# A change to a kernel

A Trainium2 kernel in raw Bass. Each change is traced through the code before it is run; then its result is given, and at the end why.

## The inputs

From the reference program:

~~~python
kernel_name = 'mk_gnn_resnorm_d2_gnn_r8_1f0eac'
~~~

The reference program's inputs, by name, type and shape:

~~~text
x: float32 [6250, 256]
src: int32 [206250]
dst: int32 [206250]
L0_gnn_Wq: float32 [256, 256]
L0_gnn_Wk: float32 [256, 256]
L0_gnn_Wv: float32 [256, 256]
L0_gnn_O_w: float32 [256, 256]
L0_gnn_O_b: float32 [256]
L0_gnn_ln1_w: float32 [256]
L0_gnn_ln1_b: float32 [256]
L0_gnn_f1_w: float32 [256, 512]
L0_gnn_f1_b: float32 [512]
L0_gnn_f2_w: float32 [512, 256]
L0_gnn_f2_b: float32 [256]
L0_gnn_ln2_w: float32 [256]
L0_gnn_ln2_b: float32 [256]
L0_gnn_gru_w_ih: float32 [256, 768]
L0_gnn_gru_w_hh: float32 [256, 768]
L0_gnn_gru_b_ih: float32 [768]
L0_gnn_gru_b_hh: float32 [768]
L1_gnn_W: float32 [256, 256]
L1_gnn_a: float32 [512]
~~~

## The kernel

This version passes the check below. Parts that the changes do not touch are left out, as marked.

~~~python
from contextlib import ExitStack, contextmanager
import numpy as np
import concourse.bass as bass
from concourse import mybir
F32 = mybir.dt.float32
F32R = mybir.dt.float32r
BF16 = mybir.dt.bfloat16
F16 = mybir.dt.float16
I32 = mybir.dt.int32
ALU = mybir.AluOpType
ACT = mybir.ActivationFunctionType
AX = mybir.AxisListType
P = 128
N_NODES = 6250
N_EDGES = 206250
D = 256
# ... lines 17 to 20 left out
FC = D_FFN // P
TILES = -(-N_NODES // P)
GROUP = 7
GROUPS = TILES // GROUP
HALF = GROUP * P // 2
ROWS = TILES * P
TRASH = ROWS
EROW = 64
SLOTS = 3
EDGE_TILES = -(-(N_EDGES + SLOTS * P) // (EROW * P)) * EROW
EDGES = EDGE_TILES * P
HT = D + 2
# ... lines 33 to 44 left out
class Kit:
# ... lines 46 to 48 left out
    def sb(self, name, shape, dt=F32):
        return self.ctx.enter_context(self.nc.sbuf_tensor(name, shape, dt))
    def ps(self, name, shape, dt=F32):
        return self.ctx.enter_context(self.nc.psum_tensor(name, shape, dt))
    def sem(self, name):
        self.sems.append(self.ctx.enter_context(self.nc.semaphore(name)))
        return self.sems[-1]
# ... lines 56 to 67 left out
def lasting(nc, kit):
    c = {"ident": kit.sb("ident", [P, P]), "half": kit.sb("minus_half", [P, 1]), "flag": kit.sb("edges_irregular", [1, 1], I32),
         "st": kit.sb("s_and_t", [P, TILES, 2])}
    zeroed = kit.sem("ident_zeroed")
    with nc.Block() as block:
        @block.gpsimd
        def _(pool):
            nc.gpsimd.memset(c["ident"][:], 0.0).then_inc(zeroed, 1)
# ... lines 76 to 82 left out
class UpdateWeights:
# ... lines 84 to 89 left out
        self.rows = kit.sb("rows", [P, 6, D])
# ... lines 91 to 94 left out
    def load_first(self, sp):
        sp.dma_start(self.wo[:], split_rows(self.w["O_w"])).then_inc(self.first_in, 16)
        for j, name in enumerate(("O_b", "ln1_w", "ln1_b", "f2_b", "ln2_w", "ln2_b")):
            sp.dma_start(self.rows[:, j, :], self.w[name].partition_broadcast(P)).then_inc(self.first_in, 16)
# ... lines 99 to 106 left out
    def fold(self, nc, dve):
# ... lines 108 to 110 left out
        nc.vector.tensor_tensor(g[:, :, 0:2 * D], g[:, :, 0:2 * D], self.whh[:, :, 0:2 * D], ALU.add).then_inc(self.folded, 1)
        nc.vector.tensor_tensor(self.brz[:], self.bih[:, 0:4], self.bhh[:, 0:4], ALU.add).then_inc(self.folded, 1)
        n = 3
        for k in range(KC):
            for j in range(2):
# ... lines 116 to 118 left out
                nc.vector.tensor_reduce(self.w1[:, k, D + j:D + j + 1], self.junk[:], AX.X, ALU.add).then_inc(self.folded, 1)
# ... lines 120 to 124 left out
def tile_steps(eng, step, delay):
    for T in range(PASS):
        step(T, T % QUAD)
    with eng.Fori(1, LAST_TILE // PASS) as i:
        for u in range(PASS):
            step(PASS * i + u, u % QUAD)
    for T in range(LAST_TILE, TILES + delay):
        step(T, T % QUAD)
def attention_rows(nc, kit, c, w, x, x1_out, parts):
    with ExitStack() as tmp:
        def sb(name, shape, dt=F32):
            return tmp.enter_context(nc.sbuf_tensor(name, shape, dt))
        def ps(name, shape):
            return tmp.enter_context(nc.psum_tensor(name, shape, F32))
# ... lines 139 to 153 left out
        products, reduced, maxed = kit.sem("qk_products_done"), kit.sem("scores_reduced"), kit.sem("scores_maxed")
        shifted, exped = kit.sem("scores_shifted"), kit.sem("scores_exped")
        summed, inverted, probs = kit.sem("probs_summed"), kit.sem("probs_inverted"), kit.sem("probs_ready")
        av_ready, x1_ready = kit.sem("av_products_ready"), kit.sem("x1_ready")
        x1_summed = kit.sem("x1_summed")
        x1_stored = [kit.sem(f"x1_stored{n}") for n in range(QUAD)]
        high, low = kit.sem("x1_high"), kit.sem("x1_low")
        def is_tile(t):
            return not isinstance(t, int) or 0 <= t < TILES
        def free(eng, sem, t, slots):
# ... lines 164 to 170 stand in the diff
            @block.sync
            def _(sp):
                def step(T, u):
                    if is_tile(T):
                        free(sp, xT_in_psum, T, QUAD)
                        sp.dma_start(xt[:, u, :], x[rows(T), :]).then_inc(x_loaded[u], 16)
                    if isinstance(T, int) and T == 0:
                        for j, name in enumerate(("Wq", "Wk", "Wv")):
                            sp.dma_start(wqkv[:, :, j * D:(j + 1) * D], split_rows(w[name])).then_inc(w_loaded, 16)
                tile_steps(sp, step, 0)
            @block.tensor
            def _(pe):
                def step(T, u):
                    if is_tile(T):
                        pe.wait_ge(x_loaded[u], 16 * (T // QUAD) + 16 if isinstance(T, int) else (T - u) * (16 // QUAD) + 16)
                        free(pe, v_ready, T, 2)
                        for k in range(KC):
                            last = nc.tensor.transpose(tpv[:, u % 2, k * P:(k + 1) * P], xt[:, u, k * P:(k + 1) * P],
                                                       c["ident"][:])
                        last.then_inc(xT_in_psum, 1)
                    t, s = T - 1, (u - 1) % 2
                    if is_tile(t):
                        pe.wait_ge(xT_ready, T)
                        if isinstance(T, int) and T == 1:
                            pe.wait_ge(w_loaded, 16 * 3)
                        free(pe, products, t, 2)
                        for k in range(KC):
                            nc.tensor.matmul(pqk[:, s, :], xT[:, s, k * P:(k + 1) * P], wqkv[:, k, 0:2 * D],
                                             start=(k == 0), stop=(k == KC - 1))
                        for k in range(KC):
                            last = nc.tensor.matmul(tpv[:, s, D:2 * D], xT[:, s, k * P:(k + 1) * P], wqkv[:, k, 2 * D:3 * D],
                                                    start=(k == 0), stop=(k == KC - 1))
                        last.then_inc(qkv_in_psum, 1)
                    t, s = T - 4, u % 2
                    if is_tile(t):
                        pe.wait_ge(av_ready, T - 3)
                        free(pe, low, t, 2)
                        for g in range(N_HEADS):
                            last = nc.tensor.matmul(x1_sum[:, s, 0:D], c["ident"][:], av[:, s, g].rearrange("p h d -> p (h d)"),
                                                    start=(g == 0), stop=(g == N_HEADS - 1))
                        last.then_inc(x1_summed, 1)
                tile_steps(pe, step, 4)
            @block.scalar
            def _(act):
                def step(T, u):
                    if is_tile(T):
                        act.wait_ge(xT_in_psum, T + 1)
                        free(act, qkv_in_psum, T, 2)
                        nc.scalar.copy(xT[:, u % 2, :], tpv[:, u % 2, 0:D]).then_inc(xT_ready, 1)
                    if is_tile(T - 2):
                        act.wait_ge(shifted, T - 1)
                        q = (u - 2) % QUAD
                        nc.scalar.activation(sc[:, q], sc[:, q], ACT.Exp, scale=SCORE_SCALE).then_inc(exped, 1)
                    t, q = T - 1, (u - 1) % QUAD
                    if is_tile(t):
                        act.wait_ge(qkv_in_psum, T)
                        free(act, products, t, 2)
                        nc.scalar.copy(keys[:, q % 2, :], pqk[:, q % 2, D:2 * D]).then_inc(k_ready, 1)
                        free(act, av_ready, t, QUAD)
                        nc.scalar.copy(v[:, q, :], tpv[:, q % 2, D:2 * D]).then_inc(v_ready, 1)
                    t, q = T - 5, (u - 1) % QUAD
                    if is_tile(t):
                        act.wait_ge(x1_summed, T - 4)
                        if not isinstance(T, int):
                            act.wait_ge(x1_stored[q], (T - u) * (16 // QUAD) - (16 if u >= 1 else 32))
                        elif t >= QUAD:
                            act.wait_ge(x1_stored[q], 16 * (t // QUAD))
                        nc.scalar.copy(x1[:, q, :], x1_sum[:, q % 2, 0:D]).then_inc(x1_ready, 1)
                        nc.scalar.copy(part(0, t), x1_sum[:, q % 2:q % 2 + 1, 0:D]).then_inc(high, 1)
                        act.wait_ge(x1_ready, T - 4)
                        act.dma_start(x1_out[rows(t), :], x1[:, q, :]).then_inc(x1_stored[q], 16)
# ... lines 242 to 245 left out
            def _(pool):
                def step(T, u):
                    t, q = T - 2, (u - 2) % QUAD
                    if is_tile(t):
                        pool.wait_ge(inverted, T - 1)
                        nc.gpsimd.tensor_tensor(sc[:, q], sc[:, q], rs[:, q % 2].unsqueeze(2).broadcast_to([P, N_HEADS, N_HEADS]),
                                                ALU.mult).then_inc(probs, 1)
                        pool.wait_ge(v_ready, T - 1)
                        pool.wait_ge(probs, T - 1)
                        free(pool, x1_summed, t, 2)
                        p_b = sc[:, q].rearrange("p h g -> p g h").unsqueeze(3).broadcast_to([P, N_HEADS, N_HEADS, D_HEAD])
                        v_b = v[:, q, :].rearrange("p (g d) -> p g d", g=N_HEADS).unsqueeze(2) \
                            .broadcast_to([P, N_HEADS, N_HEADS, D_HEAD])
                        nc.gpsimd.tensor_tensor(av[:, q % 2], p_b, v_b, ALU.mult).then_inc(av_ready, 1)
                tile_steps(pool, step, 2)
            @block.vector
            def _(dve):
                def step(T, u):
                    a, qa, b, qb = T - 1, (u - 1) % QUAD, T - 2, (u - 2) % QUAD
                    if is_tile(a):
                        dve.wait_ge(k_ready, T)
                        q_b = pqk[:, qa % 2, 0:D].rearrange("p (h d) -> p h d", h=N_HEADS).unsqueeze(2) \
                            .broadcast_to([P, N_HEADS, N_HEADS, D_HEAD])
                        k_b = keys[:, qa % 2, :].rearrange("p (h d) -> p h d", h=N_HEADS).unsqueeze(1) \
                            .broadcast_to([P, N_HEADS, N_HEADS, D_HEAD])
                        free(dve, reduced, a, 1)
                        nc.vector.tensor_tensor(prod[:], q_b, k_b, ALU.mult).then_inc(products, 1)
                    if is_tile(b):
                        dve.wait_ge(exped, T - 1)
                        free(dve, probs, b, 2)
                        nc.vector.tensor_reduce(sm[:, qb % 2], sc[:, qb], AX.X, ALU.add).then_inc(summed, 1)
                    if is_tile(a):
                        dve.wait_ge(products, T)
                        free(dve, shifted, a, 2)
                        nc.vector.tensor_reduce(raw[:, qa % 2, 0:N_HEADS * N_HEADS].rearrange("p (h g) -> p h g", h=N_HEADS), prod[:],
                                                AX.X, ALU.add).then_inc(reduced, 1)
                    if is_tile(b):
                        dve.wait_ge(summed, T - 1)
                        nc.vector.reciprocal(rs[:, qb % 2], sm[:, qb % 2]).then_inc(inverted, 1)
                    if is_tile(a):
                        dve.wait_ge(reduced, T)
                        free(dve, shifted, a, 2)
                        scores = raw[:, qa % 2, 0:N_HEADS * N_HEADS].rearrange("p (h g) -> p h g", h=N_HEADS)
                        nc.vector.tensor_reduce(mx[:, qa % 2], scores, AX.X, ALU.max).then_inc(maxed, 1)
                    if is_tile(a):
                        dve.wait_ge(maxed, T)
                        free(dve, av_ready, a, QUAD)
                        nc.vector.tensor_tensor(sc[:, qa], raw[:, qa % 2, 0:N_HEADS * N_HEADS].rearrange("p (h g) -> p h g", h=N_HEADS),
                                                mx[:, qa % 2].unsqueeze(2).broadcast_to([P, N_HEADS, N_HEADS]),
                                                ALU.subtract).then_inc(shifted, 1)
                    t, s = T - 5, (u - 1) % 2
                    if is_tile(t):
                        dve.wait_ge(high, T - 4)
                        nc.vector.tensor_tensor(part(1, t), x1_sum[:, s:s + 1, 0:D], part(0, t), ALU.subtract).then_inc(low, 1)
# ... lines 300 to 305 left out
def hold(eng, sem, value):
    if isinstance(value, int):
        eng.wait_ge(sem, value)
        return
    value = eng.snap(eng.to_reg(value))
    eng.wait_ge(sem, 1)
    eng.wait_ge(sem, value)
# ... lines 313 to 323 left out
def turned(*step):
    return TURNS.index(step) + 1
def update_rows(nc, kit, c, weights, x, x1, agg, xmid_out, table_out):
    with ExitStack() as tmp:
        def sb(name, shape, dt=F32):
            return tmp.enter_context(nc.sbuf_tensor(name, shape, dt))
        def ps(name, shape):
            return tmp.enter_context(nc.psum_tensor(name, shape, F32))
        xt, x1t, agt = (sb(f"u_{s}", [P, GROUP, D]) for s in ("x", "x1", "agg"))
        at, xb, h, h1, hb = (sb(f"u_{s}", [P, GROUP, D]) for s in ("attn", "x_plus_bias", "h", "h1", "h1_plus_bias"))
# ... lines 334 to 364 left out
        with nc.Block() as block:
# ... lines 366 to 377 left out
            def _(pe):
                def turn(g, use, src):
                    pe.wait_ge(tp_out, TP * g + max(0, use - 1))
                    for k in range(KC):
                        last = nc.tensor.transpose(tp[:, use % 2, k * P:(k + 1) * P], src(k), c["ident"][:])
                    last.then_inc(tp_full, 1)
                def rows_matmul(use, lhsT, rhs, chunks, cols):
                    for k in range(chunks):
                        last = nc.tensor.matmul(mo[:, use % 2, 0:cols], lhsT(k), rhs(k), start=(k == 0),
                                                stop=(k == chunks - 1))
                    last.then_inc(mo_full, 1)
                def half_matmul(slot, w, col, src, half):
                    for k in range(KC):
                        last = nc.tensor.matmul(hf[:, slot, 0:HALF], w[:, k, col:col + P],
# ... lines 392 to 394 left out
                def step(g, what, n):
# ... lines 396 to 409 left out
                    elif what == "f1":
                        pe.wait_ge(tp_out, TP * g + turned("h1", 3 if n == 0 else GROUP - 1))
                        first_time(pe, g, weights.rest_in, weights.REST)
                        for m in range(FC):
                            use = n * FC + m
# ... lines 415 to 458 left out
                nc.tensor.matmul(tp[0:1, 0, 0:P], ends[:, 2:3], c["ident"][:], start=True, stop=True).then_inc(st_turned, 1)
            @block.scalar
            def _(act):
                def evacuate(g, what, n, dst):
                    use = turned(what, n) - 1
# ... lines 464 to 470 left out
                def step(g, what, n):
                    if what == "attn":
                        act.wait_ge(mo_full, MO * g)
                        evacuate(g, what, n, tT[:, :, n * P:(n + 1) * P])
                    elif what in ("h1", "h2"):
                        act.wait_ge(o_ready, GQ * g)
                        evacuate(g, what, n, hT[:, :, n * P:(n + 1) * P])
                    elif what == "f1":
                        first_time(act, g, weights.rest_in, weights.REST)
                        for m in range(FC):
                            use = n * FC + m
                            act.wait_ge(hf_full, HF * g + use + 1)
                            nc.scalar.activation(gT[:, m, n * HALF:(n + 1) * HALF], hf[:, use % 4, 0:HALF], ACT.Relu,
                                                 bias=weights.f1_b[:, m:m + 1]).then_inc(relued, 1)
                    elif what == "gates":
                        half, m = n // KC, n % KC
                        first_time(act, g, weights.folded, weights.FOLDED)
                        if n >= 1:
                            new_gate(g, n - 1)
                        for slot, dst in ((0, rT), (1, zT)):
                            act.wait_ge(hf_full, HF * g + 2 * FC + 4 * n + slot + 1)
                            nc.scalar.activation(dst[:, m, half * HALF:(half + 1) * HALF], hf[:, slot, 0:HALF], ACT.Sigmoid,
                                                 bias=weights.brz[:, slot * KC + m:slot * KC + m + 1]).then_inc(gates, 1)
                    elif what == "gru":
                        evacuate(g, what, n, bk[:, n, :].rearrange("p (k c) -> p k c", k=KC))
                    elif what == "xmid":
                        evacuate(g, what, n, tT[:, :, n * P:(n + 1) * P])
                        if n == 1:
                            new_gate(g, GQ - 1)
                    elif what == "table":
                        act.wait_ge(mo_full, MO * g + 2 * GROUP + n + 1)
                        act.wait_ge(stored[1], 16 * g)
                        act.wait_ge(st_kept, g)
                        nc.scalar.copy(ht[:, n, :], mo[:, (2 * GROUP + n) % 2, 0:HT]).then_inc(ht_ready, 1)
# ... lines 505 to 638 left out
        def sb(what, shape, dt=F32):
            return tmp.enter_context(nc.sbuf_tensor(f"{name}_{what}", shape, dt))
        self.weighted, self.cols = weighted, HT if weighted else D
# ... lines 642 to 644 left out
        self.rows, self.old, self.recv = sb("rows", [P, self.cols]), sb("old", [P, self.cols]), sb("recv", [P, HT])
# ... lines 646 to 650 left out
        self.sums = bank
# ... lines 652 to 708 left out
        nc.gpsimd.indirect_dma_start(out, bass.IndirectOffsetOnAxis(ap=k.to[:, 0:1], axis=0), k.old[:], None) \
# ... lines 710 to 759 left out
def final_rows(nc, kit, c, xmid, sums, out):
    with ExitStack() as tmp:
        def sb(name, shape, dt=F32):
            return tmp.enter_context(nc.sbuf_tensor(name, shape, dt))
# ... lines 764 to 769 left out
        clamped, inverted, divided, summed, stats_ready, mean_ready, var_ready, rstd_ready, ready = (
            kit.sem("f_" + s) for s in ("clamped", "inverted", "divided", "summed", "stats", "mean", "var", "rstd", "ready"))
        with nc.Block() as block:
# ... lines 773 to 800 left out
            def _(dve):
                flag = dve.value_load(c["flag"][0:1, 0:1], min_val=0, max_val=1)
                with dve.If(flag == 1):
# ... lines 804 to 807 left out
                    with dve.Fori(0, GROUPS) as g:
                        for n in range(GROUP):
# ... lines 810 to 826 left out
                            nc.vector.tensor_scalar(ve[:, n:n + 1], mv[:, n, 1:2], EPS, None, ALU.add).then_inc(var_ready, 1)
# ... lines 828 to 830 left out
WINDOW = 8
WINDOWS = ROWS // WINDOW
WPT = P // WINDOW
RPW = SLOTS * P // EROW
WCHUNK = WINDOWS // GROUP
KEYS = TILES * WINDOW
# ... lines 837 to 840 left out
def prepare_edges(nc, kit, c, dst, pairs):
    c["lo"], c["key"] = kit.sb("edge_lo", [P, SLOTS, WINDOWS], F16), kit.sb("edge_key", [P, SLOTS, WINDOWS], F16)
    with ExitStack() as tmp:
        def sb(name, shape, dt=F32):
            return tmp.enter_context(nc.sbuf_tensor(name, shape, dt))
        cols = GROUP * SLOTS * P
# ... lines 847 to 851 left out
        cnt, row0, span = sb("e_count", [1, WINDOWS + 1]), sb("e_row0", [1, WINDOWS]), sb("e_span", [1, WINDOWS])
# ... lines 853 to 860 left out
        pc = tmp.enter_context(nc.psum_tensor("e_counts", [P, 2, 512], F32))
        pr = tmp.enter_context(nc.psum_tensor("e_small", [P, 512], F32))
        pf = tmp.enter_context(nc.psum_tensor("e_falls_sum", [P, 512], F32))
        pt = tmp.enter_context(nc.psum_tensor("e_turned", [P, 2, 512], F32))
        loaded, consts = kit.sem("e_loaded"), kit.sem("e_consts")
        firsts_ready, compared, counted = kit.sem("e_firsts_ready"), kit.sem("e_compared"), kit.sem("e_counted")
        step, fall_ready, row0_ready = kit.sem("e_step"), kit.sem("e_fall_ready"), kit.sem("e_row0_ready")
        small, idx_ready = kit.sem("e_small_ready"), kit.sem("e_idx_ready")
        fetched = [kit.pool_dma_sem(f"e_fetched{t}") for t in range(GROUP)]
        keys_ready, turned, kept = kit.sem("e_keys_ready"), kit.sem("e_turned_ready"), kit.sem("e_kept")
        half = (WINDOWS + 1) // 2 + 1
        parts = [(0, half), (half, WINDOWS + 1)]
        with nc.Block() as block:
# ... lines 874 to 878 left out
            def _(pool):
                nc.gpsimd.iota(bounds[:], [[WINDOW, WINDOWS + 1]], base=0, channel_multiplier=0,
                               allow_small_or_imprecise_dtypes=True).then_inc(consts, 1)
                nc.gpsimd.iota(steps[:], [[1, RPW]], base=0, channel_multiplier=0,
                               allow_small_or_imprecise_dtypes=True).then_inc(consts, 1)
                nc.gpsimd.iota(first_node[:], [[WINDOW * WCHUNK, GROUP]], base=0, channel_multiplier=WINDOW,
                               allow_small_or_imprecise_dtypes=True).then_inc(consts, 1)
                nc.gpsimd.memset(ones[:], 1.0).then_inc(consts, 1)
                nc.gpsimd.memset(onesb[:], 1.0).then_inc(consts, 1)
# ... lines 888 to 894 left out
            def _(dve):
                n = 0
                def link(ins):
                    nonlocal n
                    n += 1
                    ins.then_inc(step, 1)
                    dve.wait_ge(step, n)
                dve.wait_ge(consts, 5)
# ... lines 903 to 912 left out
                nc.vector.tensor_scalar(row0[:], cnt[:, 0:WINDOWS], 1.0, 0.0, ALU.subtract, ALU.max).then_inc(row0_ready, 1)
# ... lines 914 to 921 left out
                nc.vector.tensor_reduce(fall[:], falls[:], AX.X, ALU.add).then_inc(fall_ready, 1)
                link(nc.vector.tensor_tensor(span[:], cnt[:, 1:WINDOWS + 1], row0[:], ALU.subtract))
                dve.wait_ge(counted, LINES + 1)
                real = -(-N_NODES // WINDOW)
                link(nc.vector.tensor_scalar(span[:, 0:real], span[:, 0:real], float(RPW), None, ALU.is_gt))
                link(nc.vector.tensor_reduce(bad[:, 0:1], span[:, 0:real], AX.X, ALU.add))
                link(nc.vector.tensor_tensor(bad[:, 1:2], bad[:, 0:1], pf[0:1, 0:1], ALU.add))
                link(nc.vector.tensor_scalar(bad[:, 2:3], bad[:, 1:2], 1.0, None, ALU.min))
                nc.vector.tensor_copy(c["flag"][:], bad[:, 2:3])
                per, W = SLOTS * P, WCHUNK
                flat = ends[0:W].rearrange("p t r (e x) -> p (t r e) x", x=2)
                for t in range(GROUP):
# ... lines 934 to 938 left out
                    link(nc.vector.tensor_scalar(hi_f[0:W, e], hi_i[0:W, e], float(WINDOW), 1.0, ALU.mult, ALU.add))
                    link(nc.vector.tensor_scalar(rel[0:W, e], flat[:, e, 1], first_node[0:W, t:t + 1], None, ALU.subtract))
                    link(nc.vector.tensor_scalar(inside[0:W, e], rel[0:W, e], 0.0, None, ALU.is_ge))
                    link(nc.vector.tensor_scalar(below[0:W, e], rel[0:W, e], float(WINDOW), None, ALU.is_lt))
                    link(nc.vector.tensor_tensor(inside[0:W, e], inside[0:W, e], below[0:W, e], ALU.mult))
                    link(nc.vector.tensor_tensor(hi_f[0:W, e], hi_f[0:W, e], rel[0:W, e], ALU.add))
                    link(nc.vector.tensor_tensor(hi_f[0:W, e], hi_f[0:W, e], inside[0:W, e], ALU.mult))
                    nc.vector.tensor_scalar(hi_f[0:W, e], hi_f[0:W, e], NO_KEY, None, ALU.add).then_inc(keys_ready, 1)
            @block.tensor
            def _(pe):
                pe.wait_ge(consts, 5)
                for j in range(LINES):
                    pe.wait_ge(compared, j + 1)
                    for b, (a0, a1) in enumerate(parts):
                        last = nc.tensor.matmul(pc[0:1, b, 0:a1 - a0], onesb[:], less[:, j % 2, a0:a1], start=(j == 0),
                                                stop=(j == LINES - 1))
                    last.then_inc(counted, 1)
                pe.wait_ge(row0_ready, 1)
                for t in range(GROUP):
                    last = nc.tensor.matmul(pr[0:WCHUNK, 8 + t:9 + t], row0[:, t * WCHUNK:(t + 1) * WCHUNK], ones[0:1, 0:1],
                                            start=True, stop=True)
                last.then_inc(small, 1)
# ... lines 961 to 963 left out
                for t in range(GROUP):
                    pe.wait_ge(keys_ready, t + 1)
                    for src in (lo_f, hi_f):
                        if n >= 2:
                            pe.wait_ge(kept, n - 1)
                        for k in range(SLOTS):
                            a0 = (t * SLOTS + k) * P
                            last = nc.tensor.transpose(pt[:, n % 2, k * P:k * P + WCHUNK], src[0:WCHUNK, a0:a0 + P],
                                                       c["ident"][0:WCHUNK, 0:WCHUNK])
                        last.then_inc(turned, 1)
                        n += 1
            @block.scalar
            def _(act):
                n = 0
                for t in range(GROUP):
                    for dst_t in (c["lo"], c["key"]):
                        act.wait_ge(turned, n + 1)
                        nc.scalar.copy(dst_t[:, :, t * WCHUNK:(t + 1) * WCHUNK],
                                       pt[:, n % 2, 0:SLOTS * P].rearrange("p (k w) -> p k w", k=SLOTS)[:, :, 0:WCHUNK]) \
                            .then_inc(kept, 1)
# ... lines 984 to 1018 stand in the diff
                flag = sp.value_load(c["flag"][0:1, 0:1], min_val=0, max_val=1)
                with sp.If(flag == 0):
                    def step(s, k, i, build, use):
# ... lines 1022 to 1034 stand in the diff
            @block.gpsimd
            def _(pool):
                flag = pool.value_load(c["flag"][0:1, 0:1], min_val=0, max_val=1)
                with pool.If(flag == 0):
                    nc.gpsimd.iota(n128[:], [[1, P]], base=0, channel_multiplier=0,
                                   allow_small_or_imprecise_dtypes=True).then_inc(consts, 1)
                    nc.gpsimd.iota(n392[:], [[1, KEYS]], base=0, channel_multiplier=0,
                                   allow_small_or_imprecise_dtypes=True).then_inc(consts, 1)
                    def step(s, k, i, build, use):
                        if build:
                            if use:
                                pool.wait_ge(hot, WPT * (s - 1))
                            for j, what in enumerate((c["lo"], c["key"])):
                                last = nc.gpsimd.tensor_copy(ends[:, k, j], what[:, :, bass.ds(WPT * s, WPT)])
                            last.then_inc(ends_ready, 1)
                    steps(pool, step)
                with pool.Else():
                    edge_walk_pool(nc, pool, walk, x1, agg)
            @block.vector
# ... lines 1054 to 1067 stand in the diff
                                nc.vector.tensor_scalar(lo1[:, h, q, :], n128[:], ends[:, k, 0, q, j:j + 1], None, ALU.is_equal)
                                last = nc.vector.tensor_scalar(key1[:, h, q, :], n392[:], ends[:, k, 1, q, j:j + 1], None,
                                                               ALU.is_equal)
                            last.then_inc(hot, 1)
                    steps(dve, step)
                with dve.Else():
                    edge_walk_vector(nc, dve, walk)
            @block.tensor
# ... lines 1076 to 1114 stand in the diff
            @block.scalar
            def _(act):
                flag = act.value_load(c["flag"][0:1, 0:1], min_val=0, max_val=1)
                with act.If(flag == 0):
                    def step(s, k, i, build, use):
                        o = 1 - k
                        for n in range(TILES):
                            j, q = n // SLOTS, n % SLOTS
                            if build and j < WPT and q == SLOTS - 1:
# ... lines 1124 to 1143 stand in the diff
def weigh_and_sum(nc, kit, c, src, dst, table, counts, sums, xmid, out):
    cols = GROUP * P
    slots = 4
    with ExitStack() as tmp:
        def sb(name, shape, dt=F32):
            return tmp.enter_context(nc.sbuf_tensor(name, shape, dt))
        high, low = sb("d_rows_high", [P, TILES, HT], F32R), sb("d_rows_low", [P, TILES, HT], F32R)
        s_exp = sb("d_s_exp", [P, TILES * P])
        t_cap, t_scale = sb("d_t_cap", [P, TILES]), sb("d_t_scale", [P, TILES])
        diag, ones = sb("d_diag", [P, 2, 512]), sb("d_ones", [P, P])
        cnt = sb("d_counts", [P, GROUP, cols], F16)
        wgt, wh, wl = sb("d_weights", [P, slots, cols]), sb("d_weights_high", [P, slots, cols], F32R), \
            sb("d_weights_low", [P, slots, cols], F32R)
# ... lines 1157 to 1160 left out
        acc = tmp.enter_context(nc.psum_tensor("d_acc", [P, GROUP + 1, 512], F32))
        walk = EdgeWalk(kit, tmp, nc, "l1", True, acc[:, 0, :])
        weighted, rounded, split, used = kit.sem("d_weighted"), kit.sem("d_rounded"), kit.sem("d_split"), kit.sem("d_used")
        done = kit.sem("d_done")
        kept = [kit.sem(f"d_kept{r}") for r in range(GROUP)]
# ... lines 1166 to 1176 left out
        ROWS_AHEAD = 4
        KEEP = 2
        FINISH = 4
        def groups(eng, body):
            body(0, False)
            with eng.Fori(0, (GROUPS - 1) // 2) as i:
                for k in range(2):
                    body(2 * i + 1 + k, True)
        def free_block(eng, sem, J, t):
            back = {0: 3, 1: 3, 2: 3, 3: GROUP}.get(t % GROUP, slots)
            if not isinstance(J, int) or J * TILES + t >= back:
                eng.wait_ge(sem, J * TILES + t + 1 - back)
# ... lines 1189 to 1192 left out
        with nc.Block() as block:
            @block.sync
            def _(sp):
                flag = sp.value_load(c["flag"][0:1, 0:1], min_val=0, max_val=1)
                with sp.If(flag == 0):
                    def load_rows(g):
                        if g >= 2:
                            sp.wait_ge(low_ready, GROUP * (g - 1))
                        sp.dma_start(staged[g % 2][:], table[g * cols:(g + 1) * cols, :].rearrange("(r p) c -> p r c", p=P)) \
                            .then_inc(tab_in[g % 2], 16)
                    def store(J):
                        sp.wait_ge(ready, J * GROUP + GROUP)
                        sp.dma_start(out[bass.ds(J * cols, cols), :].rearrange("(r p) c -> p r c", p=P),
                                     y[:, :, 0:D]).then_inc(stored, 16)
                    def body(J, finish):
                        for t in range(TILES):
                            g, at = divmod(t + ROWS_AHEAD, GROUP)
                            if not finish and at == 0 and 2 <= g < GROUPS:
# ... lines 1211 to 1217 stand in the diff
                                    store(J - 1)
                                else:
                                    sp.wait_ge(low_ready, GROUP * (GROUPS - 1))
                                sp.dma_start(xm[:, :, 0:D], xmid[bass.ds(J * cols, cols), :].rearrange("(r p) c -> p r c", p=P)) \
                                    .then_inc(xm_in, 16)
                    load_rows(0)
                    load_rows(1)
                    groups(sp, body)
                    for r in range(GROUP):
# ... lines 1227 to 1230 left out
                with sp.Else():
                    edge_walk_sync(nc, sp, walk, src, dst, sums)
            @block.vector
            def _(dve):
                flag = dve.value_load(c["flag"][0:1, 0:1], min_val=0, max_val=1)
                with dve.If(flag == 0):
# ... lines 1237 to 1244 left out
                    def diagonals(q):
                        if q >= 2:
                            dve.wait_ge(spread, q - 1)
                        for t in range(q * per, min(TILES, (q + 1) * per)):
                            last = nc.vector.tensor_scalar(diag[:, q % 2, t % per * P:(t % per + 1) * P], c["ident"][:],
                                                           c["st"][:, t, 0:1], None, ALU.mult)
                        last.then_inc(diag_ready, 1)
# ... lines 1252 to 1257 left out
                    def invert(J):
                        dve.wait_ge(kept[GROUP - 1], J + 1)
# ... lines 1260 to 1262 left out
                    def add_and_stats(J, r):
# ... lines 1264 to 1266 left out
                        nc.vector.scalar_tensor_tensor(out=y[:, r, 0:D], in0=y[:, r, 0:D], scalar=rd[:, r:r + 1],
                                                       in1=xm[:, r, 0:D], op0=ALU.mult, op1=ALU.add).then_inc(added, 1)
# ... lines 1269 to 1273 left out
                        nc.vector.tensor_scalar(ve[:, r:r + 1], mv[:, r, 1:2], EPS, None, ALU.add).then_inc(var_ready, 1)
# ... lines 1275 to 1320 left out
            def _(act):
                flag = act.value_load(c["flag"][0:1, 0:1], min_val=0, max_val=1)
                with act.If(flag == 0):
# ... lines 1324 to 1328 left out
                    def keep_spread(q):
                        act.wait_ge(spread, q + 1)
                        at = spread_cols(q)
# ... lines 1332 to 1339 left out
                    def keep(J):
                        act.wait_ge(stored, 16 * J)
                        for r in range(GROUP):
# ... lines 1343 to 1346 left out
                            nc.scalar.activation(y[:, r, :], acc[:, r, 0:HT], ACT.Relu).then_inc(kept[r], 1)
                    def round_high(J, t):
                        act.wait_ge(weighted, J * TILES + t + 1)
                        free_block(act, used, J, t)
                        nc.scalar.copy(wh[:, slot(t), :], wgt[:, slot(t), :]).then_inc(rounded, 1)
# ... lines 1352 to 1366 left out
            def _(pool):
                flag = pool.value_load(c["flag"][0:1, 0:1], min_val=0, max_val=1)
                with pool.If(flag == 0):
                    nc.gpsimd.memset(ones[:], 1.0).then_inc(ones_ready, 1)
                    with pool.Fori(0, GROUPS) as J:
# ... lines 1372 to 1374 left out
                with pool.Else():
                    edge_walk_pool(nc, pool, walk, table, sums)
            @block.tensor
            def _(pe):
                flag = pe.value_load(c["flag"][0:1, 0:1], min_val=0, max_val=1)
                with pe.If(flag == 0):
                    def spread_sources(q):
# ... lines 1382 to 1384 left out
                        at = spread_cols(q)
                        nc.tensor.matmul(acc[:, GROUP, 0:at.stop - at.start], ones[:], diag[:, q % 2, 0:at.stop - at.start],
# ... lines 1387 to 1390 left out
                    def body(J):
                        for t in range(TILES):
                            pe.wait_ge(low_ready, t + 1)
                            pe.wait_ge(split, J * TILES + t + 1)
                            for r in range(GROUP):
                                if t == 0 and not isinstance(J, int):
                                    pe.wait_ge(kept[r], J)
# ... lines 1398 to 1400 left out
                                last = nc.tensor.matmul(acc[:, r, 0:HT], b, high[:, t, :], start=False, stop=(t == TILES - 1))
                                if t == TILES - 1 and r < GROUP - 1:
                                    last.then_inc(done, 1)
                            last.then_inc(used, 1)
                            if isinstance(J, int) and FIRST + t < spreads:
# ... lines 1406 to 1411 left out
def build(nc, a, out):
    w = {n: a["L0_gnn_" + n] for n in _WEIGHTS}
    w["L1_W"], w["L1_a"] = a["L1_gnn_W"], a["L1_gnn_a"]
    def scratch(name, shape):
        return nc.dram_tensor(name, shape, F32, kind="Internal").ap()
    x1, xmid = scratch("x1_table", [ROWS, D]), scratch("xmid", [ROWS, D])
    table = scratch("node_table", [ROWS, HT])
    agg, sums = scratch("agg", [ROWS + P, D]), scratch("sums", [ROWS + P, HT])
    counts = nc.dram_tensor("edge_counts", [ROWS, ROWS], F16, kind="Internal").ap()
    with ExitStack() as ctx:
        kit = Kit(nc, ctx)
# ... lines 1423 to 1429 stand in the diff
                count_and_sum(nc, k, c, parts, a["dst"], a["src"], x1, agg, counts)
        with kit.stage() as k:
            update_rows(nc, k, c, UpdateWeights(k, w), a["x"], x1, agg, xmid, table)
        with kit.stage() as k:
            weigh_and_sum(nc, k, c, a["src"], a["dst"], table, counts, sums, xmid, out)
        with kit.stage() as k:
            final_rows(nc, k, c, xmid, sums, out)
def _pad(a, n, fill):
    a = np.asarray(a)
    return np.concatenate([a, np.full((n - a.shape[0],) + a.shape[1:], fill, a.dtype)])
def kernel(**inputs):
# ... lines 1441 to 1454 left out
    build(nc, aps, out)
    r = _run(nc, [arrays], core_ids=[0])
    return r.results[0]["out_rows"][:N_NODES]
~~~

## The check

Each version is built for the chip and then run in the instruction-level simulator with its race detector on. The run must end, and the outputs must be finite and agree with the reference within bounds. A version can fail by a data race, a semaphore race, a deadlock, NaN or inf, wrong values, a read of memory that it has not written, or a refusal by the build. The simulator fills memory that was never written with NaN and refuses most reads of bytes that still belong to an earlier tile. The race detector takes semaphore waits and drains, with what follows from them, as order. Queue order serves between TensorE's matmuls and transposes, except in the row-tile case below; on another engine it does not order a compute instruction's write after an earlier compute instruction's read, whatever the distance. It also counts as data races, when nothing orders them, two engines on one PSUM bank and 32-partition quadrant, reads included; two matmuls from different row tiles of one tiling mode into one bank and quadrant; and two Pool instructions in which different Q7 cores both read or both write the same 16 partitions, the cores being counted from each operand's start partition. A wait on an engine's compute instruction covers its earlier compute instructions. Most reads of SBUF or PSUM bytes last written under another tensor's name are refused, padding included.

## Change 1, to the kernel above

~~~diff
--- before.py
+++ after.py
@@ -164,7 +164,7 @@
             if not isinstance(t, int) or t >= slots:
                 eng.wait_ge(sem, t + 1 - slots)
         def part(k, t):
-            return parts[:, k, t:t + 1, :] if isinstance(t, int) else parts[:, k, bass.ds(t, 1), :]
+            return parts[:, t:t + 1, k, :] if isinstance(t, int) else parts[:, bass.ds(t, 1), k, :]
         def rows(t):
             return bass.ds(t * P, P)
         with nc.Block() as block:
@@ -984,35 +984,35 @@
                         n += 1
 assert SLOTS * WPT < TILES
 HOT_SLOTS = 4
-TURNED = 512 // P
-BANKS = -(-TILES // TURNED)
 def count_and_sum(nc, kit, c, x1_parts, dst, src, x1, agg, counts):
     with ExitStack() as tmp:
         def sb(name, shape, dt=F32):
             return tmp.enter_context(nc.sbuf_tensor(name, shape, dt))
         n128, n392 = sb("b_nodes", [P, P], BF16), sb("b_keys", [P, KEYS], F16)
-        identr = sb("b_ident", [P, P], F32R)
         ends = sb("b_ends", [P, 2, 2, SLOTS, WPT])
         lo1, key1 = sb("b_lo_hot", [P, HOT_SLOTS, SLOTS, P], BF16), sb("b_key_hot", [P, HOT_SLOTS, SLOTS, KEYS], BF16)
         ca = sb("b_counts", [P, 2, TILES, P], F32R)
-        cb = sb("b_counts_turned", [P, 2, TILES * P], F16)
+        c16 = sb("b_counts_16", [P, 2, TILES, P], F16)
         sums = sb("b_sums", [P, 2, D])
         pcnt = tmp.enter_context(nc.psum_tensor("b_pcounts", [P, 4, 512], F32))
-        pturn = tmp.enter_context(nc.psum_tensor("b_pturned", [P, 2, 512], F32))
         pagg = tmp.enter_context(nc.psum_tensor("b_pagg", [P, 2, 512], F32))
         walk = EdgeWalk(kit, tmp, nc, "l0", False, pagg[:, 0, :])
-        consts, ident_ready = kit.sem("b_consts"), kit.sem("b_ident_ready")
+        consts = kit.sem("b_consts")
         ends_ready, hot, built, kept = kit.sem("b_ends_ready"), kit.sem("b_hot"), kit.sem("b_built"), kit.sem("b_kept")
-        turned, cb_ready, summed = kit.sem("b_turned"), kit.sem("b_turned_kept"), kit.sem("b_summed")
+        summed, half_kept = kit.sem("b_summed"), kit.sem("b_half_kept")
         sums_ready = [kit.sem(f"b_sums_ready{k}") for k in range(2)]
-        cb_stored = [kit.sem(f"b_counts_stored{k}") for k in range(2)]
+        c16_stored = [kit.sem(f"b_counts_stored{k}") for k in range(2)]
         sums_stored = [kit.sem(f"b_sums_stored{k}") for k in range(2)]
         def steps(eng, step):
             step(0, 0, 0, True, False)
-            with eng.Fori(0, (TILES - 1) // 4) as i:
-                for k in range(4):
-                    step(4 * i + 1 + k, (1 + k) % 2, 2 * i + k // 2, True, True)
+            step(1, 1, 0, True, True)
+            with eng.Fori(0, (TILES - 3) // 2) as i:
+                for k in range(2):
+                    step(2 * i + 2 + k, k, i + k, True, True)
+            step(TILES - 1, (TILES - 1) % 2, (TILES - 2) // 2, True, True)
             step(TILES, TILES % 2, (TILES - 1) // 2, False, True)
+        def older(s, k, i):
+            return None if isinstance(s, int) and s < 2 else (bass.ds((s - 2) * P, P), i - k)
         with nc.Block() as block:
             @block.sync
             def _(sp):
@@ -1022,13 +1022,17 @@
                         if use:
                             o = 1 - k
                             rows = bass.ds((s - 1) * P, P)
-                            sp.wait_ge(cb_ready, BANKS * s)
-                            sp.dma_start(counts[rows, :], cb[:, o, :]).then_inc(cb_stored[o], 16)
-                            sp.wait_ge(sums_ready[o], i + 1)
-                            sp.dma_start(agg[rows, :], sums[:, o, :]).then_inc(sums_stored[o], 16)
+                            sp.wait_ge(kept, WPT * s)
+                            sp.dma_start(counts[rows, :], c16[:, o].rearrange("p t w -> p (t w)")).then_inc(c16_stored[o], 16)
+                        if older(s, k, i):
+                            rows, n = older(s, k, i)
+                            sp.wait_ge(sums_ready[k], n + 1)
+                            sp.dma_start(agg[rows, :], sums[:, k, :]).then_inc(sums_stored[k], 16)
                     steps(sp, step)
+                    sp.wait_ge(sums_ready[0], (TILES + 1) // 2)
+                    sp.dma_start(agg[(TILES - 1) * P:TILES * P, :], sums[:, 0, :]).then_inc(sums_stored[0], 16)
                     for o in range(2):
-                        sp.wait_ge(cb_stored[o], 16 * ((TILES + 1 - o) // 2))
+                        sp.wait_ge(c16_stored[o], 16 * ((TILES + 1 - o) // 2))
                         sp.wait_ge(sums_stored[o], 16 * ((TILES + 1 - o) // 2))
                 with sp.Else():
                     edge_walk_sync(nc, sp, walk, dst, src, agg)
@@ -1054,14 +1058,21 @@
             def _(dve):
                 flag = dve.value_load(c["flag"][0:1, 0:1], min_val=0, max_val=1)
                 with dve.If(flag == 0):
-                    nc.vector.tensor_copy(identr[:], c["ident"][:]).then_inc(ident_ready, 1)
                     dve.wait_ge(consts, 2)
+                    def add_halves(o, copied):
+                        dve.wait_ge(half_kept, copied)
+                        nc.vector.tensor_tensor(sums[:, o, :], pagg[:, o, D:2 * D], sums[:, o, :], ALU.add) \
+                            .then_inc(sums_ready[o], 1)
                     def step(s, k, i, build, use):
                         if not build:
+                            add_halves(k, s - 1)
+                            add_halves(1 - k, s)
                             return
                         dve.wait_ge(ends_ready, s + 1)
                         for j in range(WPT):
                             h = j % HOT_SLOTS
+                            if j == HOT_SLOTS and older(s, k, i):
+                                add_halves(k, s - 1)
                             if use or j >= HOT_SLOTS:
                                 dve.wait_ge(built, WPT * s + j + 1 - HOT_SLOTS)
                             for q in range(SLOTS):
@@ -1076,39 +1087,33 @@
             def _(pe):
                 flag = pe.value_load(c["flag"][0:1, 0:1], min_val=0, max_val=1)
                 with pe.If(flag == 0):
-                    pe.wait_ge(ident_ready, 1)
                     def step(s, k, i, build, use):
                         o = 1 - k
                         def use_source_tile(hi):
-                            bank, at = hi // TURNED, hi % TURNED
                             if hi == 0:
                                 pe.wait_ge(kept, WPT * s)
                                 pe.wait_ge(sums_ready[o], i)
-                            for m in range(2):
-                                last = nc.tensor.matmul(pagg[:, o, 0:D], ca[:, o, hi, :], x1_parts[:, m, hi, :],
-                                                        start=(hi == 0 and m == 0), stop=(hi == TILES - 1 and m == 1))
+                            last = nc.tensor.matmul(pagg[:, o, :], ca[:, o, hi, :], x1_parts[:, hi].rearrange("p m d -> p (m d)"),
+                                                    start=(hi == 0), stop=(hi == TILES - 1))
                             if hi == TILES - 1:
                                 last.then_inc(summed, 1)
-                            if at == 0:
-                                pe.wait_ge(cb_ready, BANKS * (s - 1) + max(bank - 1, 0))
-                            last = nc.tensor.matmul(pturn[:, bank % 2, at * P:(at + 1) * P], ca[:, o, hi, :], identr[:],
-                                                    start=True, stop=True)
-                            if at == TURNED - 1 or hi == TILES - 1:
-                                last.then_inc(turned, 1)
-                        for n in range(TILES):
-                            j, q = n // SLOTS, n % SLOTS
-                            if build and j < WPT:
-                                if q == 0 and j % 2 == 0:
+                        for j in range(WPT):
+                            if build:
+                                if j % 2 == 0:
                                     pe.wait_ge(hot, WPT * s + j + 2)
                                     if use or j >= 4:
                                         pe.wait_ge(kept, WPT * s + j - 2)
                                 h = j % HOT_SLOTS
-                                ins = nc.tensor.matmul(pcnt[:, j % 4, 0:KEYS], lo1[:, h, q, :], key1[:, h, q, :],
-                                                       start=(q == 0), stop=(q == SLOTS - 1))
-                                if q == SLOTS - 1:
-                                    ins.then_inc(built, 1)
+                                for q in range(SLOTS):
+                                    ins = nc.tensor.matmul(pcnt[:, j % 4, 0:KEYS], lo1[:, h, q, :], key1[:, h, q, :],
+                                                           start=(q == 0), stop=(q == SLOTS - 1))
+                                ins.then_inc(built, 1)
                             if use:
-                                use_source_tile(n)
+                                for hi in range(SLOTS * j, SLOTS * j + SLOTS):
+                                    use_source_tile(hi)
+                        if use:
+                            for hi in range(SLOTS * WPT, TILES):
+                                use_source_tile(hi)
                     steps(pe, step)
                 with pe.Else():
                     edge_walk_tensor(nc, pe, walk)
@@ -1124,20 +1129,14 @@
                                 act.wait_ge(built, WPT * s + j + 1)
                                 if j == 0 and use:
                                     act.wait_ge(summed, s - 1)
-                                    act.wait_ge(turned, BANKS * (s - 1))
-                                nc.scalar.copy(ca[:, k, :, j * WINDOW:(j + 1) * WINDOW],
-                                               pcnt[:, j % 4, 0:KEYS].rearrange("p (t w) -> p t w", w=WINDOW)).then_inc(kept, 1)
-                            if use and (n % TURNED == TURNED - 1 or n == TILES - 1):
-                                bank = n // TURNED
-                                act.wait_ge(turned, BANKS * (s - 1) + bank + 1)
-                                if bank == 0:
-                                    act.wait_ge(cb_stored[o], 16 * i)
-                                at, m = bank * TURNED * P, min(TURNED, TILES - bank * TURNED) * P
-                                nc.scalar.copy(cb[:, o, at:at + m], pturn[:, bank % 2, 0:m]).then_inc(cb_ready, 1)
+                                    act.wait_ge(c16_stored[k], 16 * (i + 1 - k))
+                                window = pcnt[:, j % 4, 0:KEYS].rearrange("p (t w) -> p t w", w=WINDOW)
+                                nc.scalar.copy(ca[:, k, :, j * WINDOW:(j + 1) * WINDOW], window)
+                                nc.scalar.copy(c16[:, k, :, j * WINDOW:(j + 1) * WINDOW], window).then_inc(kept, 1)
                         if use:
                             act.wait_ge(summed, s)
                             act.wait_ge(sums_stored[o], 16 * i)
-                            nc.scalar.copy(sums[:, o, :], pagg[:, o, 0:D]).then_inc(sums_ready[o], 1)
+                            nc.scalar.copy(sums[:, o, :], pagg[:, o, 0:D]).then_inc(half_kept, 1)
                     steps(act, step)
                 with act.Else():
                     edge_walk_scalar(nc, act, walk)
@@ -1211,7 +1210,8 @@
                                 load_rows(g)
                             if not isinstance(J, int) or t >= GROUP:
                                 sp.wait_ge(weighted, J * TILES + t + 1 - GROUP)
-                            sp.dma_start(cnt[:, t % GROUP, :], counts[t * P:(t + 1) * P, bass.ds(J * cols, cols)]) \
+                            sp.dma_start_transpose(cnt[:, t % GROUP, :].rearrange("p (h l) -> p h l", l=P),
+                                                   counts[t * P:(t + 1) * P, bass.ds(J * cols, cols)]) \
                                 .then_inc(cnt_in[t % GROUP], 16)
                             if t == TILES - GROUP:
                                 if finish:
@@ -1423,7 +1423,7 @@
         c = lasting(nc, kit)
         with kit.stage() as edges:
             prepare_edges(nc, edges, c, a["dst"], a["pairs"])
-            parts = edges.sb("x1_parts", [P, 2, TILES, D], F32R)
+            parts = edges.sb("x1_parts", [P, TILES, 2, D], F32R)
             with edges.stage() as k:
                 attention_rows(nc, k, c, w, a["x"], x1, parts)
             with edges.stage() as k:
~~~

### Trace

1. The hunks in order.
- `part(k, t)`: index order becomes tile, then high/low, in `parts`.
- `count_and_sum` allocations: `identr`, `cb`, `pturn`, `ident_ready`, `turned` and `cb_ready` go; `c16` F16 [P, 2, TILES, P], `half_kept` and `c16_stored` come. `steps` is re-cut and `older` is new.
- Sync: counts are stored from `c16`, sums one step later, with a tail store.
- Vector: `add_halves` adds two halves of `pagg`.
- Tensor: one 512-column matmul per source tile; the turning matmuls go.
- Scalar: two copies per window, and a half copy of `pagg`.
- `weigh_and_sum`: the counts load becomes `dma_start_transpose`.
- `build`: `x1_parts` becomes [P, TILES, 2, D].

2. Layout of `parts`. Writes are `part(0, t)` from ScalarE and `part(1, t)` from VectorE, both [P, 1, D], matching `x1_sum[:, s:s + 1, 0:D]`. The reader `x1_parts[:, hi].rearrange("p m d -> p (m d)")` takes 512 contiguous F32R elements: high in 0:256, low in 256:512. The total size is unchanged and every tile is written before this stage. No mismatch.

3. Constants: TILES = 49, WINDOW = 8, WPT = 16, SLOTS = 3, KEYS = 392. The old `steps` gave i = (s-1)//2. The new one gives s=1: k=1, i=0. The loop runs 23 trips: s=2: k=0, i=0; s=3: k=1, i=1; s=24 (trip 11): k=0, i=11; s=47: k=1, i=23. Then s=48: k=0, i=23, and s=49: k=1, i=24. All equal (s-1)//2, with k = s%2.

4. Does `older` name the right tile and count? At s=2 it gives tile 0, n=0; at s=3 tile 1, n=0; at s=4 tile 2, n=1; at s=48 tile 46, n=23; at s=49 tile 47, n=23. Tile 46 is the 24th of parity 0 and tile 47 the 24th of parity 1, so `n + 1` is right. The tail waits `sums_ready[0]` for 25 and stores tile 48. The final waits are 16·25 and 16·24, matching 25 even and 24 odd tiles.

5. `pagg` banks. Bank o at step s sums tile s-1: `start=(hi == 0)`, `stop=(hi == TILES - 1)`, 512 fp32 columns. The Trainium skill states that one matmul output is at most one bank, 512 fp32, and that the start flag clears the bank's bits; only one group is open in each bank, so nothing clears a neighbour. ScalarE reads 0:D after `summed` ≥ s and increments `half_kept`; VectorE reads D:2D after `half_kept` ≥ s. Could the two readers collide on one bank? VectorE waits for ScalarE's finished copy of that same tile. ScalarE's next copy is from the other bank, and its following one in this bank needs `summed`, behind TensorE's `pe.wait_ge(sums_ready[o], i)`. TensorE at s=3 waits `sums_ready[0]` ≥ 1, given by VectorE's addition of tile 0; at s=49 it needs 24, tile 46's addition. The bank is exclusive in turn.

6. `sums` slot o. ScalarE writes at step s after `sums_stored[o]` ≥ 16·i: i earlier tiles of that parity, all stored. VectorE adds in place with one PSUM input and one SBUF input, ordered by `half_kept`. Sync stores after `sums_ready`. The store's read is closed before the next ScalarE write by `sums_stored`, and the next VectorE write follows that through `half_kept`.

7. `ca` and `c16`. At s with j=0, ScalarE waits `summed` ≥ s-1, which is TensorE's last read of tile s-2, the previous holder of `ca[:, k]`. The turning matmuls, the other former readers, are gone together with their `turned` wait. For `c16`, the wait is 16·(i+1-k): s=1 gives 0, s=2 gives 16 (tile 0), s=3 gives 16 (tile 1), s=4 gives 32, s=48 gives 16·24 (tiles 0 to 46 even). Right on every trip. `kept` sits on the second copy, so a wait covers the first copy too. Sync waits `kept` ≥ 16·s, so all 16 windows of tile s-1, 128 columns by 49 tiles, are written before the store. Nothing unwritten is sent.

8. Shared semaphores with two DMAs in flight: is a count ever mixed? The store of tile s-1 on `c16_stored[o]` follows a `kept` value reached only after ScalarE waited for the store of tile s-3. The same chain holds for `sums_stored`, the tail store included: its `sums_ready[0]` of 25 follows ScalarE's wait for 16·24. Only one is outstanding per semaphore.

9. Deadlock. VectorE at step s, j=4 waits `half_kept` ≥ s-1, the end of ScalarE's step s-1. That needs TensorE's step s-1, which needs `hot` up to 16·s, already issued by VectorE, and `sums_ready` of tile s-4, added in VectorE's step s-2. It also needs Sync's store of tile s-4, issued at Sync's step s-2, after `kept` 16·(s-2). ScalarE's j=0 wait for `c16` of tile s-2 needs Sync's step s-1, preceded only by the sums of tile s-4. TensorE's first build at step s needs `hot` 16·s+2, within the four slots VectorE may fill before its addition. At s=49 VectorE adds tile 47 (`half_kept` 48), then tile 48 (49). No cycle.

10. `pcnt`: even j waits `kept` ≥ 16·s+j-2, so banks j and j+1 mod 4 have had both copies. `hot` and `built` counts are unchanged. TensorE takes source tiles 0 to 47 through j, then 48; each once.

11. The values of `counts`. Formerly row s·P+w, column hi·P+lo held the pair count, since the matmul by identity turned each block. Now row s·P+lo, column hi·P+w holds it. The load needs cnt[p, h, l] = counts[t·P+l, (7J+h)·P+p]: a transpose of each 128-column block. The new operand is source [128, 896] and destination [128, 7, 128] viewed as (h, l). A transpose yielding source column h·128+p at partition p, block h, gives exactly this.

12. Is the transpose legal? The Trainium skill's DMA page wants HWDGE, a 2-byte dtype, an SBUF destination, partitions in multiples of 16 and 32-byte alignment. This is Sync, F16, 128 rows; slots step 1792 B = 56·32. The base address of `cnt` and the builder's treatment of a register column offset are not printed. The warning about two transposing streams does not bite on the printed lines: all the transposes come from Sync. `cnt_in` and `weighted` guards are kept.

13. Space: `c16` takes 2·49·128·2 B, as `cb` did; `identr` and two PSUM banks are released. `agg` rows and the Else branches keep their shapes.

14. Weighing: the semaphore and bank chains close on all trips tried, and the block layout comes out the same. The riskiest access is the transposed counts load, closed by the `(h l)` view of `cnt` and its dtype; the remaining doubt is whether the builder takes that form with a register offset. The forecast is a pass.

Verdict before the run: it passes the check (chance of passing: 77 in 100).

### Result

The version passed the check.

## Why change 1 passed

A near version failed with a data race:

~~~text
RaceCondition: Single-core race (core 0)
READ(b_sums) without proper synchronization with prior op WRITE(b_sums) which is DVE instruction #679, but this READ is only synchronized with DVE instructions through #654. The current op is SDMA packets on HWDGE queue of SP (qSPDynamicHW) engines 0,1,2,3,4,5,6,7,8,9,10,11,12,13,14,15 (#56 on engine 0).
Prior Instruction I-2693 : DVE TensorTensor wait:S[b_half_kept]>=R[DVE_tmp_2690] out=[dt.float32@b_sums_set:[[512, 128], [1, 256]]] in=[dt.float32@b_pagg_set+256:[[1024, 128], [1, 256]], dt.float32@b_sums_set:[[512, 128], [1, 256]]] op=AluOpType.add  update:S[b_sums_ready0]++1
[cut]
~~~

From that version to this one:

~~~diff
--- before.py
+++ after.py
@@ -1013,5 +1013,5 @@
             step(TILES, TILES % 2, (TILES - 1) // 2, False, True)
         def older(s, k, i):
-            return None if isinstance(s, int) and s < 2 else (bass.ds((s - 2) * P, P), i + k - 1)
+            return None if isinstance(s, int) and s < 2 else (bass.ds((s - 2) * P, P), i - k)
         with nc.Block() as block:
             @block.sync
~~~

The easiest place to break is the store of `sums`, now one step late and preceded by an addition on another engine. `older` supplies the count: with `i - k`, Sync's `sp.wait_ge(sums_ready[k], n + 1)` asks for 1 at s=2 (tile 0), 1 at s=3 (tile 1) and 24 at s=48 (tile 46). Each is the number of additions made in that slot when `add_halves` has finished the tile being stored.

The near version has `i + k - 1`. For an even slot, k=0, this is i-1, so the wait is for i: 0 at s=2, 23 at s=48, always one addition short. Sync may then store `sums[:, 0, :]` while VectorE's addition is still to come. The message fits: the read of `b_sums` is a DMA on SP's queue, the unordered write is the TensorTensor add that updates `b_sums_ready0`, the even slot. It does not say which tile.

For odd slots the near count is one too many: s=3 asks for 2 where tile 1 is the first addition (its effect not run).

The deciding rule is the check's: a write and a read on different queues need a wait that covers the write.

The trace in hindsight. Step 4 decided it: n=0 at s=2 and s=3, 23 at s=48 and at s=49, with the tail waiting for 25, all recount correctly, and the four values of n are the counts that the near version gets wrong (the tail's 25 is the same in both). Steps 5 and 6 close the bank and slot turns, and step 9 the cycles. The doubt in step 12, the builder's acceptance of `dma_start_transpose` with a register column offset and the unprinted base of `cnt`, rested on what is not printed; the pass settles it for the build and the simulator, not for a chip. Step 11's block layout is borne out by the values agreeing within the check's bounds.

To carry over. When a store is moved a step later behind a new addition in a two-slot buffer, recount the semaphore target for both parities at the first, middle and last steps; an index that is off by one can be short in one slot and long in the other.
